# A change to a kernel

A Trainium2 kernel in raw Bass. Each change is traced through the code before it is run; then its result is given, and at the end why.

## The inputs

The reference program's inputs, by name, type and shape:

~~~text
x: float32 [3125, 128]
src: int32 [100000]
dst: int32 [100000]
edge_attr_16: float32 [100000, 16]
edge_attr_2: float32 [100000, 2]
edge_type_8: int32 [100000]
L0_gnn_W1: float32 [258, 128]
L0_gnn_b1: float32 [128]
L0_gnn_gamma: float32 [128]
L0_gnn_beta: float32 [128]
L0_gnn_W2: float32 [128, 128]
L0_gnn_b2: float32 [128]
L1_gnn_W: float32 [128, 128]
L1_gnn_b: float32 [128]
L1_gnn_gamma: float32 [128]
L1_gnn_beta: float32 [128]
L2_gnn_W1: float32 [8, 128, 128]
L2_gnn_root1: float32 [128, 128]
L2_gnn_b1: float32 [128]
L2_gnn_W2: float32 [8, 128, 128]
L2_gnn_root2: float32 [128, 128]
L2_gnn_b2: float32 [128]
L2_gnn_W3: float32 [8, 128, 128]
L2_gnn_root3: float32 [128, 128]
L2_gnn_b3: float32 [128]
L3_gnn_req_emb: float32 [1, 16]
L3_gnn_W1f: float32 [160, 128]
L3_gnn_b1f: float32 [128]
L3_gnn_W2f: float32 [128, 128]
L3_gnn_b2f: float32 [128]
L3_gnn_W1b: float32 [160, 128]
L3_gnn_b1b: float32 [128]
L3_gnn_W2b: float32 [128, 128]
L3_gnn_b2b: float32 [128]
L3_gnn_Wu: float32 [128, 128]
L3_gnn_bu: float32 [128]
L3_gnn_eps: float32 [1]
~~~

## The kernel

This version passes the check below. Parts that the changes do not touch are left out, as marked.

~~~python
import concourse.bass as bass
from concourse import mybir
from contextlib import ExitStack
F32, I32, BF16 = mybir.dt.float32, mybir.dt.int32, mybir.dt.bfloat16
ALU, ACT, AX = mybir.AluOpType, mybir.ActivationFunctionType, mybir.AxisListType
ds = bass.ds
N, F, E, R = 3125, 128, 100000, 8
P = 128
NW = -(-N // P)
NWP = NW + NW % 2
LAST = N - (NW - 1) * P
ACC = NW * P
B = 13
# ... lines 14 to 17 left out
TH = -(-(HALF // P + NW) // BODY) * BODY
T1 = 2 * TH
PS_, LS = 125, E // 125
PD, LD = 100, E // 100
PH = PD // 2
# ... lines 23 to 25 left out
CHUNK = 125
EPS = 1e-5
NKEY = NW * R
G0, G1 = 7, 6
NEG = -3.0e38
SIGNALS = {
# ... lines 32 to 46 left out
    "scatter_go": "(a place for a wait before scatters)",
# ... lines 48 to 71 left out
    "gather_go": "(a place for a wait before gathers)",
# ... lines 73 to 75 left out
    "gathered3": "rows of an odd batch, layer 1",
    "gathered4": "rows of an even batch, layer 2",
# ... lines 78 to 84 stand in the diff
    "onehot_turned": "transposed, in PSUM",
# ... lines 86 to 93 stand in the diff
    "c_in1": "c of an odd one",
    "scaled": "c times the batch norm's scale",
# ... lines 96 to 125 left out
        self.sem, self.n = ctx.enter_context(nc.semaphore(name)), 0
def signals(nc, ctx):
    return {name: Signal(nc, ctx, name) for name in SIGNALS}
def passed(S, **added):
    for name, k in added.items():
        S[name].n += k
class Chain:
    def __init__(self, eng, signal):
        self.eng, self.steps, self.sem, self.n = eng, signal, signal.sem, signal.n
# ... lines 135 to 146 left out
def over_w(ap, w):
    return ap.unsqueeze(1).to_broadcast([P, w, F])
# ... lines 149 to 160 left out
    def sb(self, name, shape, dt=F32):
        return self.ctx.enter_context(self.nc.sbuf_tensor(self.unique(name), shape, dt))
    def ps(self, name, shape, dt=F32):
        return self.ctx.enter_context(self.nc.psum_tensor(self.unique(name), shape, dt))
# ... lines 165 to 167 left out
    def __init__(self, nc, m, S, name, cols, transposed=False, py=None, pt=None, y_cols=None):
        self.nc, self.cols, self.transposed, self.S = nc, cols, transposed, S
# ... lines 170 to 173 left out
        self.py = m.ps(f"{name}_psum", [P, 2, -(-cols // 512) * 512]) if py is None else py
    def scalar(self, act, src, outs, l=0):
        nc, S = self.nc, self.S
# ... lines 177 to 205 left out
    def tensor(self, pe, ident, weight, per, l=0, extra=None):
        nc, S = self.nc, self.S
# ... lines 208 to 229 left out
    def sync(self, sp, table, per, l=0):
        S = self.S
# ... lines 232 to 239 left out
    def passed(self, per, calls=1):
        added = {"p_back": NWP, "p_made": NWP, "p_taken": per * NWP}
        if not self.transposed:
            added |= {"p_copied": NWP, "p_turned": NWP}
        if self.y is not None:
            added |= {"p_stored0": 8 * NWP, "p_stored1": 8 * NWP}
        passed(self.S, **{k: v * calls for k, v in added.items()})
# ... lines 247 to 249 left out
    n0 = step.n
    with v.Fori(0, NW) as b:
        step.n = n0 + b
        step(nc.vector.tensor_scalar(mask, win, col[0:parts, ds(b, 1)], 0.0, ALU.is_equal, ALU.add,
                                     accum_out=cnt[:, ds(b, 1)]))
    step.n = n0 + NW
def rank_edges(nc, v, step, win, ones, mask, cum, sel, col, base, pos, parts):
    n0 = step.n
    with v.Fori(0, NW) as b:
        step.n = n0 + b * 4
# ... lines 260 to 263 left out
    step.n = n0 + 4 * NW
def stage_setup(nc, S, top, front, d, K):
    K["rec0_sb"] = front.sb("rec0_sb", [PS_, LS, REC0])
    K["pos0"] = front.sb("pos0", [PS_, LS])
    K["win0"] = front.sb("win0", [PS_, LS])
    K["lo0"] = front.sb("lo0", [PS_, LS])
# ... lines 270 to 276 left out
    with Memory(nc) as m:
# ... lines 278 to 287 left out
        ones, mask, cum, sel = (work[:, i, :] for i in range(4))
# ... lines 289 to 303 left out
            sp.dma_start(K["X"][0:LAST, NW - 1, :], d["x"][(NW - 1) * P:N, :]).then_inc(x_in.sem, 16)
# ... lines 305 to 313 left out
        def _(pool):
            step = Chain(pool, S["pool_steps"])
            nc.gpsimd.memset(K["X"][:, :, :], 0.0).then_inc(zeroed.sem, 1)
# ... lines 317 to 328 left out
        def _(v):
            step = Chain(v, S["vector_steps"])
            col, row = K["col"], K["row"]
# ... lines 332 to 334 left out
            step(nc.vector.memset(K["pos0"][:, :], 0.0))
            v.wait_ge(S["iota_made"].sem, 3)
# ... lines 337 to 342 stand in the diff
            step(nc.vector.tensor_scalar(K["before_half"][:, :], K["before_half"][:, :], K["half1"][:, 0:1], None,
                                         ALU.is_equal))
# ... lines 345 to 348 left out
            step(nc.vector.tensor_scalar(K["valid"][:, NW - 1:NW], row[:, 0:1], float(LAST), None, ALU.is_lt))
            v.wait_ge(ids_in.sem, 32)
            win, rec = K["win0"][:, :], K["rec0_sb"]
# ... lines 352 to 358 left out
            step(nc.vector.tensor_tensor_scan(base[:, :], K["ones"][0:PS_, 0:NW], tot[0:PS_, :], -1.0,
                                              ALU.mult, ALU.add))
# ... lines 361 to 367 left out
            step(nc.vector.scalar_tensor_tensor(K["lo0"][:, :], win, -float(P), rec[:, :, 0], ALU.mult, ALU.add))
# ... lines 369 to 374 left out
            proj.tensor(pe, K["ident"], lambda c, e: K["W1ab"][:, c:e], 3)
            pe.wait_ge(S["window_counts"].sem, 1)
            nc.tensor.matmul(pref[0:PS_, 0:NW], K["before"][0:PS_, 0:PS_], cnt[:, :], start=True, stop=True)
            nc.tensor.matmul(pref[:, 64:64 + NW], K["ones"][0:PS_, :], cnt[:, :], start=True, stop=True)\
# ... lines 379 to 384 left out
    passed(S, ids_in=32, window_counts=1, prefix_ready=1, attrs_in=16, weights_in=16 * len(loads), iota_made=3, zeroed=2)
def tile_table(nc, step, K, tmp, tot, tiles, first_row, limit, tab):
# ... lines 387 to 390 left out
    ones = K["ones"][:, 0:NW]
# ... lines 392 to 408 left out
    step(v.tensor_scalar(tab[0:rows, 0, :], red[0:rows, 2, :], dd[0:rows, 0:1], float(limit), ALU.add, ALU.min))
    step(v.tensor_scalar(tab[0:rows, 1, :], red[0:rows, 0, :], float(P), None, ALU.mult))
# ... lines 411 to 417 stand in the diff
        srcI, dstI, typI, posI = (m.sb(n, [PD, LD], I32) for n in ("by_dst_src", "by_dst_dst", "by_dst_type", "pos1_i"))
        work = m.sb("by_dst_work", [PD, 5, LD])
        pos, lo, key, place = (m.sb(n, [PD, LD]) for n in ("pos1", "lo1", "key1", "place1"))
        attr = m.sb("attr_chunk", [PD, CHUNK, EAD])
        rec = m.sb("rec_chunk", [PD, CHUNK, REC1])
# ... lines 423 to 429 stand in the diff
               m.sb("tile_r", [P, 3, BODY]))
# ... lines 431 to 436 stand in the diff
        cps = m.ps("count_psum", [P, 2, 512])
        mps = m.ps("mean_psum", [P, 512])
        fps = m.ps("small_psum", [P, 512])
        block = m.block()
        ones, mask, cum, sel, win = (work[:, i, :] for i in range(5))
        @block.sync
        def _(sp):
            for t, name in ((dstI, "dst"), (typI, "edge_type_8"), (srcI, "src")):
                sp.dma_start(t[:, :], d[name].rearrange("(p t) -> p t", p=PD)).then_inc(S["ids_in"].sem, 16)
# ... lines 446 to 449 left out
            def body(i, first):
                if not first:
                    sp.wait_ge(S["rec_out"].sem, 48 * i)
                at = ds(i * CHUNK, CHUNK)
                sp.dma_start(attr[:, :, :], attrs[:, at, :]).then_inc(S["attrs_in"].sem, 16)
                sp.wait_ge(S["rec_made"].sem, 5 * i + 5)
                sp.dma_start(given[:, at, :], rec[:, :, :]).then_inc(S["rec_out"].sem, 16)
                for h in range(2):
                    sp.dma_start(halves[h][:, at, :], rec[h * PH:(h + 1) * PH, :, :]).then_inc(S["rec_out"].sem, 16)
            peeled(sp, LD // CHUNK, body)
            sp.wait_ge(S["rec_out"].sem, 48 * (LD // CHUNK))
# ... lines 461 to 513 left out
        def _(act):
            act.wait_ge(S["ids_in"].sem, S["ids_in"].n + 48)
            def body(i, first):
                if not first:
                    act.wait_ge(S["rec_out"].sem, 48 * i)
                at = ds(i * CHUNK, CHUNK)
# ... lines 520 to 525 left out
        def _(v):
            step = Chain(v, S["vector_steps"])
            col = K["col"]
# ... lines 529 to 545 left out
                step(nc.vector.tensor_tensor_scan(start, K["ones"][0:PD, 0:NW], tot[0:PD, h, :], float(first_row),
                                                  ALU.mult, ALU.add))
# ... lines 548 to 563 left out
            def dst_body(i, first):
                for k in range(COLS):
                    t = i * COLS + k
# ... lines 567 to 584 stand in the diff
            tile_table(nc, step, K, tmp, K["tot0"][:, :], T0, 0, E, tab[:, 0, :, :])
            for h in range(2):
# ... lines 587 to 589 left out
            v.wait_ge(S["counted"].sem, LD + LS)
            inv = K["inv_count"]
            step(nc.vector.tensor_copy(inv[:, :], cps[:, 0, 0:NKEY]))
# ... lines 593 to 599 stand in the diff
                step(nc.vector.tensor_reduce(red[:, i, :], big[:, :, :].rearrange("p w f -> p f w"), AX.X, ALU.add))
            v.wait_ge(S["attr_summed"].sem, 1)
            step(nc.vector.tensor_copy(ea_b[:, :], fps[0:2, P:2 * P]))
            nc.vector.tensor_tensor(red[:, 0, :], red[:, 0, :], red[:, 1, :], ALU.add).then_inc(S["mean_parts"].sem, 1)
            v.wait_ge(S["mean_ready"].sem, 1)
# ... lines 605 to 612 left out
        def _(pe):
# ... lines 614 to 616 left out
            nc.tensor.matmul(pref[:, 128:128 + NW], K["in_half1"][0:PD, :], cnt[:, :], start=True, stop=True)                .then_inc(S["prefix_ready"].sem, 1)
            nc.tensor.transpose(fps[:, 2 * P:3 * P], K["W_l1"][:, :], K["ident"][:, :]).then_inc(S["weight_turned"].sem, 1)
            nc.tensor.matmul(fps[0:2, P:2 * P], K["ea2_sum"][:, :], K["ones"][0:PS_, :], start=True, stop=True)                .then_inc(S["attr_summed"].sem, 1)
            pe.wait_ge(S["moved"].sem, 1)
            nc.tensor.matmul(fps[0:1, 0:1], flag[:, 1:2], K["ones"][0:PD, 0:1], start=True, stop=True)                .then_inc(S["moved_sum"].sem, 1)
            for j in range(2):
# ... lines 623 to 635 stand in the diff
            pe.wait_ge(S["mean_parts"].sem, 1)
            nc.tensor.matmul(mps[:, 0:F], K["ones"][:, :], red[:, 0, :], start=True, stop=False)
            nc.tensor.matmul(mps[:, 0:F], ea_b[:, :], K["W1c"][:, :], start=False, stop=True)                .then_inc(S["mean_ready"].sem, 1)
    passed(S, ids_in=48, window_counts=1, prefix_ready=1, attrs_in=16 * (LD // CHUNK), iota_made=1, mean_parts=1,
# ... lines 640 to 645 stand in the diff
    if isinstance(count, int) and count <= 0 and not (isinstance(base, int) and base + count > 0):
        return
    eng.wait_ge(signal.sem, signal.n + base + count)
# ... lines 649 to 658 left out
def clear_acc(nc, K, psum):
    for c in range(0, ACC, 512):
        last = nc.tensor.matmul(psum[:, c:c + 512], K["zeros"][:, 0:P], K["zeros"][:, :], start=True, stop=True)
# ... lines 662 to 676 left out
def stage_edge_mlp(nc, S, top, d, K):
# ... lines 678 to 691 stand in the diff
        bodies = T0 // BODY
        loc, tab = K["loc0"], K["tab0"]
        @block.sync
        def _(sp):
# ... lines 696 to 702 stand in the diff
        @block.gpsimd
        def _(pool):
            def batch(b, h, i):
                need(pool, S["c_made"], NG * (b - 1))
                need(pool, S["batch_ready"], b + 1)
                pool.sem_inc(S["gather_go"].sem, 1)
# ... lines 709 to 714 left out
        def _(v):
            step = Chain(v, S["vector_steps"])
            n0 = step.n
            def add(b, h, i):
                need(v, gathered[h], GATHERED * (i + 1))
                need(v, stored[h], 16 * i)
                for g, (s, e) in enumerate(GROUPS):
                    need(v, S["h_made"], NG * b + g + 1)
# ... lines 723 to 739 stand in the diff
                        last = nc.vector.tensor_scalar(oh[:, h, u, :], K["col"][:, 0:P], loc[:, ds(b * B + u, 1)], None,
                                                       ALU.is_equal)
                    last.then_inc(S["onehot_made"].sem, 1)
                if h:
# ... lines 744 to 753 stand in the diff
                .then_inc(S["var_made"].sem, 1)
            v.wait_ge(S["root_made"].sem, 1)
            step(nc.vector.reciprocal(scale[:, :], var))
            step(nc.vector.tensor_tensor(scale[:, :], scale[:, :], K["gamma0"][:, :], ALU.mult))
# ... lines 758 to 774 stand in the diff
                for g, (s, e) in enumerate(GROUPS):
                    need(act, S["onehot_turned"], NG * b + g + 1)
# ... lines 777 to 785 stand in the diff
            for s in stored:
# ... lines 787 to 791 left out
        def _(pe):
            def turn(b, h, g):
                s, e = GROUPS[g]
# ... lines 795 to 814 stand in the diff
                    if g + 1 < NG:
# ... lines 816 to 819 left out
                    for u in range(s, e):
                        o = ps_h[:, g % 2, (u - s) * F:(u - s + 1) * F]
                        nc.tensor.matmul(o, ohT[:, g % 2, (u - s) * P:(u - s + 1) * P], K["PNf"][:, ds(win[u], F)],
# ... lines 823 to 843 stand in the diff
        block = m.block()
        c_in = (S["c_in0"], S["c_in1"])
        bodies = T0 // BODY
# ... lines 847 to 853 stand in the diff
        @block.gpsimd
# ... lines 855 to 868 stand in the diff
                                        K["loc0"][:, ds(b * B, B)].unsqueeze(2).to_broadcast([P, B, P]),
                                        ALU.is_equal).then_inc(S["onehot_made"].sem, 1)
            batches(v, bodies, batch)
            nc.vector.memset(K["ST"][:, ACC:], 0.0)
            v.wait_ge(S["summed"].sem, S["summed"].n + 2 * bodies)
# ... lines 874 to 876 left out
        def _(act):
# ... lines 878 to 884 stand in the diff
            clear_acc(nc, K, acc)
            def batch(b, h, i):
                win = offsets(pe, K["tab0"], 1, b, (NW - 1) * P)
                need(pe, S["onehot_made"], b + 1)
                need(pe, S["messages_made"], b + 1)
                for u in range(B):
                    last = nc.tensor.matmul(acc[:, ds(win[u], P)], msg[:, h, u, :], oh[:, h, u, :], start=False,
                                            stop=True, skip_group_check=True)
                last.then_inc(S["summed"].sem, 1)
            batches(pe, bodies, batch)
    n = 2 * bodies
    passed(S, messages_made=n, summed=n, onehot_made=n)
def stage_nodes0(nc, S, top, d, K):
    with Memory(nc) as m:
# ... lines 899 to 901 left out
        Y = m.sb("Y0", [P, NWP, F])
# ... lines 903 to 905 left out
        X = K["X"][:, 0:NW, :]
        outs = [(slice(0, F), win_of(Y), None)]
        scale = lambda w: K["dinv"][:, ds(w, 1)]
# ... lines 909 to 931 left out
            p_tab.tensor(pe, K["ident"], lambda c, e: K["W_l1T"][:, :], 2)
            passed(S, p_back=-NWP, p_made=-NWP, p_taken=-NWP)
        @block.vector
        def _(v):
# ... lines 936 to 944 left out
            v.wait_ge(S["p_taken"].sem, S["p_taken"].n + NWP)
# ... lines 946 to 949 left out
            v.sem_inc(S["nodes_made"].sem, 1)
# ... lines 951 to 953 left out
    passed(S, weights_in=32, var_made=2, root_made=2, nodes_made=1)
def stage_gcn(nc, S, top, d, K):
# ... lines 956 to 971 stand in the diff
                off = offsets(sp, tab, 0, b, E + GAP)
                need(sp, slots_in[h], GATHERED * i)
                for u in range(B):
                    sp.dma_start(slots[:, ds(b * B + u, 1), :].rearrange("p o c -> p (o c)"),
                                 d["rec1"][ds(off[u], P), 0:REC0]).then_inc(slots_in[h].sem, 16)
            batches(sp, bodies, batch)
        @block.gpsimd
        def _(pool):
            def batch(b, h, i):
                need(pool, S["summed"], b - 1)
                need(pool, S["batch_ready"], b + 1)
                pool.sem_inc(S["gather_go"].sem, 1)
# ... lines 984 to 989 left out
        def _(v):
# ... lines 991 to 997 stand in the diff
                step(nc.vector.tensor_tensor(rel[:, :, :], rel[:, :, :], inv[:, h, :, :], ALU.mult))
                step(nc.vector.tensor_reduce(K["weight"][:, at], rel[:, :, :], AX.X, ALU.add))
            def batch(b, h, i):
                step.n = n0 + 4 * b - (0 if isinstance(b, int) and b == 0 else 3)
                at = ds(b * B, B)
# ... lines 1003 to 1005 left out
                step(nc.vector.tensor_tensor(loc[:, at], slots[:, at, 1], loc[:, at], ALU.subtract))
# ... lines 1007 to 1012 stand in the diff
                if not (isinstance(b, int) and b == 0):
# ... lines 1014 to 1017 left out
            v.wait_ge(S["summed"].sem, S["summed"].n + n)
            step(nc.vector.tensor_copy(K["ACC"][:, 0:ACC], acc[:, 0:ACC]))
            step.end()
# ... lines 1021 to 1032 stand in the diff
        def _(pe):
            clear_acc(nc, K, acc)
            def batch(b, h, i):
                win = offsets(pe, tab, 1, b, (NW - 1) * P)
                win_r = offsets(pe, tab, 2, b, (NW - 1) * R)
                def add(u):
                    return nc.tensor.matmul(acc[:, ds(win[u], F)], oh[:, h, u, :], rows[:, h, u, :], start=False,
# ... lines 1040 to 1062 stand in the diff
        rows = m.sb("rows_l1", [P, 3, F])
        part = m.sb("part_sums", [P, 2, F])
        ps = m.ps("node_psum", [P, 2, 512])
        block = m.block()
        X, V = K["X"][:, 0:NW, :], K["ACC"].rearrange("p (w f) -> p w f", f=F)
# ... lines 1068 to 1075 left out
        def _(v):
# ... lines 1077 to 1082 left out
            step(nc.vector.tensor_tensor(V, V, over_f(K["valid"][:, :], NW), ALU.mult))
            nc.vector.tensor_reduce(part[:, 0, :], V.rearrange("p w f -> p f w"), AX.X, ALU.add)\
                .then_inc(S["mean_parts"].sem, 1)
            v.wait_ge(S["mean_ready"].sem, S["mean_ready"].n + 1)
            step(nc.vector.tensor_scalar(part[:, 0, :], ps[:, 0, 0:F], 1.0 / N, None, ALU.mult))
            step(nc.vector.tensor_tensor(V, V, over_w(part[:, 0, :], NW), ALU.subtract))
            step(nc.vector.tensor_tensor(big[:, :, :], V, over_f(K["valid"][:, :], NW), ALU.mult))
            step(nc.vector.tensor_tensor(big[:, :, :], big[:, :, :], big[:, :, :], ALU.mult))
            nc.vector.tensor_reduce(part[:, 1, :], big[:, :, :].rearrange("p w f -> p f w"), AX.X, ALU.add)\
                .then_inc(S["mean_parts"].sem, 1)
            v.wait_ge(S["mean_ready"].sem, S["mean_ready"].n + 2)
# ... lines 1094 to 1106 left out
                pe.wait_ge(S["mean_parts"].sem, S["mean_parts"].n + i + 1)
                nc.tensor.matmul(ps[:, i, 0:F], K["ones"][:, :], part[:, i, :], start=True, stop=True)\
                    .then_inc(S["mean_ready"].sem, 1)
# ... lines 1110 to 1113 left out
    passed(S, weights_in=48, mean_parts=2, mean_ready=2, var_made=2, root_made=2)
# ... lines 1115 to 1121 left out
        idx = m.sb("rows", [P, 2, B], I32)
        oh = m.sb("onehot", [P, 2, B, P])
        rows = m.sb("Y_rows", [P, 2, B, F])
        st = m.sb("node_stats", [P, 2, NW])
        ps = m.ps("acc", [P, 4096])
        proj = Projection(nc, m, S, "p3", C, y_cols=R * F, py="later", pt="later")
        proj.py = ps[:, 0:3072].rearrange("p (k c) -> p k c", k=2)
# ... lines 1129 to 1131 left out
        bodies, n = T1 // BODY, 2 * (T1 // BODY)
        slots, loc, tab = K["slots1"], K["loc1"], K["tab1"]
# ... lines 1134 to 1172 left out
            step(nc.vector.tensor_copy(U[:, :, :], K["X"][:, :, :]))
# ... lines 1174 to 1181 left out
                                                   ALU.mult, ALU.add).then_inc(S["batch_ready"].sem, 1)
# ... lines 1183 to 1185 left out
                        last = nc.vector.tensor_scalar(oh[:, h, u, :], K["col"][:, 0:P], loc[:, t], K["weight"][:, t],
                                                       ALU.is_equal, ALU.mult)
# ... lines 1188 to 1190 left out
                v.wait_ge(S["summed"].sem, S["summed"].n + l * n + n)
# ... lines 1192 to 1205 left out
                proj.tensor(pe, K["ident"], lambda c, e: W[:, ds(l, 1), c:e].rearrange("p o c -> p (o c)"), 2, l)
# ... lines 1207 to 1215 left out
                    last.then_inc(S["summed"].sem, 1)
                batches(pe, bodies, batch)
    proj.passed(2, L)
    passed(S, weights_in=48 * L, batch_ready=L * n, onehot_made=L * n, summed=L * n, nodes_made=L + 1, var_made=1,
             root_made=1)
# ... lines 1221 to 1252 left out
            nc.vector.tensor_scalar(req[:, :], K["ones"][0:EAD, :], K["one"][0:EAD, 0:1], None, ALU.mult)\
# ... lines 1254 to 1262 left out
            proj.tensor(pe, K["ident"], lambda c, e: W[:, :], 1, extra=(K["ones"][0:1, :], const[0:1, :]))
# ... lines 1264 to 1267 left out
    passed(S, weights_in=16 * len(loads), zeroed=1)
def stage_directional(nc, S, top, d, K):
    with Memory(nc) as m:
        attr = m.sb("attr", [P, 2, B, EAD])
        attrT = m.sb("attrT", [P, 2, 2, P])
        idx = m.sb("rows", [P, 2, B], I32)
        oh = m.sb("onehot", [P, 2, B, P])
        rows = m.sb("T3_rows", [P, 2, B, F])
        msg = m.sb("messages", [P, 2, B, F])
        acc = m.ps("acc", [P, 4096])
        block = m.block()
        attr_in, gathered = (S["slots_in0"], S["slots_in1"]), (S["gathered6"], S["gathered7"])
        bodies, n = TH // BODY, 2 * (TH // BODY)
# ... lines 1281 to 1287 stand in the diff
                def batch(b, h, i):
                    off = offsets(sp, tab, 0, half * (TH // B) + b, E + GAP)
# ... lines 1290 to 1294 left out
        def _(pool):
            for half in range(2):
                def batch(b, h, i):
                    need(pool, S["c_made"], NG * (b - 1), half * NG * n)
                    need(pool, S["batch_ready"], b + 1, half * n)
                    pool.sem_inc(S["gather_go"].sem, 1)
# ... lines 1301 to 1306 left out
        def _(v):
            for half in range(2):
                nc.vector.memset(K["STf" if half == 0 else "STb"][:, ACC:], 0.0)
                def add(b, h, i):
                    need(v, gathered[h], GATHERED * (i + 1), half * GATHERED * bodies)
                    need(v, S["summed"], b - 1, half * n)
                    for g, (s, e) in enumerate(GROUPS):
                        need(v, S["h_made"], NG * b + g + 1, half * NG * n)
                        nc.vector.tensor_tensor(msg[:, h, s:e, :].rearrange("p t f -> p (t f)"),
                                                bank[:, 0:(e - s) * F],
                                                rows[:, h, s:e, :].rearrange("p t f -> p (t f)"), ALU.add)\
                            .then_inc(S["c_made"].sem, 1)
                def batch(b, h, i):
                    at = ds(half * TH + b * B, B)
                    need(v, gathered[h], GATHERED * i, half * GATHERED * bodies)
                    nc.vector.tensor_scalar(idx[:, h, :], slots[:, at, 0], 2.0, float(half), ALU.mult, ALU.add)\
                        .then_inc(S["batch_ready"].sem, 1)
# ... lines 1324 to 1328 left out
                    for u in range(B):
                        last = nc.vector.tensor_scalar(oh[:, h, u, :], K["col"][:, 0:P],
# ... lines 1331 to 1334 left out
                v.wait_ge(S["summed"].sem, S["summed"].n + (half + 1) * n)
# ... lines 1336 to 1338 left out
        def _(act):
            for half in range(2):
                def batch(b, h, i):
                    need(act, S["attr_turned"], b + 1, half * n)
                    for k, (s, e) in enumerate(PARTS):
                        w = (e - s) * EAD
                        last = nc.scalar.activation(attrT[0:w, h, k, :], bank[0:w, k * P:(k + 1) * P], ACT.Copy)
# ... lines 1346 to 1348 left out
                        nc.scalar.activation(msg[:, h, s:e, :], msg[:, h, s:e, :], ACT.Relu).then_inc(S["messages_made"].sem, 1)
# ... lines 1350 to 1358 left out
                    def add(g):
                        s, e = GROUPS[g]
                        need(pe, S["messages_made"], NG * b + g + 1, half * NG * n)
                        for u in range(s, e):
                            last = nc.tensor.matmul(acc[:, ds(win[u], P)], msg[:, h, u, :], oh[:, h, u, :], start=False,
                                                    stop=True, skip_group_check=True)
                        return last
# ... lines 1366 to 1371 left out
                    last.then_inc(S["attr_turned"].sem, 1)
# ... lines 1373 to 1385 left out
                    add(NG - 1).then_inc(S["summed"].sem, 1)
                batches(pe, bodies, batch)
    passed(S, summed=2 * n, c_made=2 * NG * n, messages_made=2 * NG * n)
def stage_output(nc, S, top, d, K, out):
    with Memory(nc) as m:
# ... lines 1391 to 1398 left out
        ps_h, ps_t, ps_o = (m.ps(n, [P, 2, 512]) for n in ("psum_h", "psum_hT", "psum_out"))
        block = m.block()
        X, Y25, hb25 = K["X"][:, 0:NW, :], Y[:, 0:NW, :], hb[:, 0:NW, :]
# ... lines 1402 to 1454 left out
                    nc.tensor.transpose(ps_t[:, k, 0:F], h[:, k, :], K["ident"][:, :]).then_inc(S["h_turned"].sem, 1)
# ... lines 1456 to 1464 left out
        def _(v):
# ... lines 1466 to 1470 left out
            step(nc.vector.tensor_tensor(hb25, over_f(K["deg_f"][:, :], NW), over_w(rows[:, 0, :], NW), ALU.mult))
# ... lines 1472 to 1483 left out
            v.wait_ge(S["out_taken"].sem, NWP)
# ... lines 1485 to 1487 left out
            v.sem_inc(S["output_made"].sem, 1)
            step.end()
def build(nc, d, out):
# ... lines 1491 to 1499 left out
    for g, T in ((0, T0), (1, T1)):
        d[f"tab{g}"] = nc.dram_tensor(f"scratch_tab{g}", [3, T], I32).ap()
    with Memory(nc) as top:
        S = signals(nc, top.ctx)
# ... lines 1504 to 1510 stand in the diff
            ("stat", [P, 1, F], F32), ("one", [P, 1], F32), ("dinv", [P, NWP], F32),
            ("tab0", [3, T0 // B * BP], I32), ("tab1", [3, T1 // B * BP], I32), ("loc0", [P, T0], F32), ("loc1", [P, T1], F32),
# ... lines 1513 to 1555 left out
~~~

## The check

Each version is built for the chip and then run in the instruction-level simulator with its race detector on. The run must end, and the outputs must be finite and agree with the reference within bounds. A version can fail by a data race, a semaphore race, a deadlock, NaN or inf, wrong values, a read of memory that it has not written, or a refusal by the build. The simulator fills memory that was never written with NaN and refuses most reads of bytes that still belong to an earlier tile.

## Change 1, to the kernel above

~~~diff
--- before.py
+++ after.py
@@ -78,7 +78,6 @@
     "gathered5": "rows of an odd batch, layer 2",
     "gathered6": "rows of an even batch, layer 3",
     "gathered7": "rows of an odd batch, layer 3",
-    "attr_copied": "a batch's attributes copied to a fixed place",
     "attr_turned": "transposed, in PSUM",
     "attr_back": "and in SBUF",
     "onehot_made": "one-hot matrices of a group or batch",
@@ -86,8 +85,8 @@
     "onehot_back": "and in SBUF",
     "h_made": "products of a group's tiles in PSUM",
     "c_made": "the gathered rows added to them",
-    "squared": "a group's squares",
-    "squares_added": "summed over their edges",
+    "squared": "squares of a batch",
+    "squares_added": "added to their sum",
     "c_stored0": "c of an even batch in DRAM",
     "c_stored1": "c of an odd batch",
     "c_in0": "c of an even batch loaded",
@@ -337,6 +336,8 @@
             step(nc.vector.tensor_scalar(K["before"][:, :], col[:, 0:P], row[:, 0:1], None, ALU.is_gt))
             nc.vector.tensor_scalar(K["ident"][:, :], col[:, 0:P], row[:, 0:1], None, ALU.is_equal)\
                 .then_inc(S["ident_made"].sem, 1)
+            step(nc.vector.tensor_copy(K["col_b"][:, :], col[:, :]))
+            step(nc.vector.tensor_copy(K["ident_b"][:, :], K["ident"][:, :]))
             step(nc.vector.tensor_scalar(K["half1"][:, :], row[:, 0:1], float(PH), None, ALU.is_ge))
             step(nc.vector.tensor_scalar(K["half0"][:, :], row[:, 0:1], float(PH), None, ALU.is_lt))
             step(nc.vector.tensor_scalar(K["before_half"][:, :], col[:, 0:P], float(PH), None, ALU.is_ge))
@@ -411,7 +412,6 @@
     step(v.tensor_scalar(tab[0:rows, 2, :], red[0:rows, 0, :], float(R), None, ALU.mult))
 def stage_sort(nc, S, top, front, d, K):
     COLS = 10
-    COUNTS = NKEY + NW
     with Memory(nc) as m:
         idx_ring = m.sb("scatter_rows", [P, COLS], I32)
         rec_ring = m.sb("scatter_recs", [P, COLS * REC1])
@@ -423,7 +423,7 @@
         cnt, base = m.sb("cnt1", [PD, NW]), m.sb("base1", [PD, NW])
         tot = m.sb("tot1", [P, 2, NW])
         ohl = m.sb("onehot_local", [P, COLS, P], BF16)
-        ohk = m.sb("onehot_key", [P, COLS, COUNTS], BF16)
+        ohk = m.sb("onehot_key", [P, COLS, NKEY], BF16)
         tab = m.sb("tile_rows", [P, 3, 3, BODY])
         tabI = m.sb("tile_rows_i", [P, 3, 3, BODY], I32)
         tmp = (m.sb("tile_i", [P, NW], I32), m.sb("tile_f", [P, 5, NW]), m.sb("tile_m", [P, BODY, NW - 1]),
@@ -431,6 +431,7 @@
         big = m.sb("mean_work", [P, NW, F])
         red = m.sb("mean_sum", [P, 2, F])
         ea_b = m.sb("attr_sum", [2, P])
+        rel_f = m.sb("counts_half0", [P, NKEY])
         flag, flagI = m.sb("flag", [PD, 2]), m.sb("flag_i", [1, 1], I32)
         zeroW = m.sb("zero_bf", [P, 512], BF16)
         pref = m.ps("prefix1_psum", [P, 512])
@@ -567,18 +568,17 @@
                     if not first:
                         v.wait_ge(S["counted"].sem, t - COLS + 1)
                     tt = ds(t, 1)
-                    nc.vector.tensor_scalar(ohl[0:PD, k, :], col[0:PD, 0:P], lo[:, tt], None, ALU.is_equal)                        .then_inc(S["onehots_made"].sem, 1)
-                    nc.vector.tensor_scalar(ohk[0:PD, k, 0:NKEY], col[0:PD, :], key[:, tt], None, ALU.is_equal)                        .then_inc(S["onehots_made"].sem, 1)
-                    nc.vector.tensor_scalar(ohk[0:PD, k, NKEY:], col[0:PD, 0:NW], win[:, tt],
-                                            K["half0"][0:PD, 0:1], ALU.is_equal, ALU.mult)                        .then_inc(S["onehots_made"].sem, 1)
+                    nc.vector.tensor_scalar(ohl[0:PD, k, :], K["col_b"][0:PD, 0:P], lo[:, tt], None, ALU.is_equal)
+                    nc.vector.tensor_scalar(ohk[0:PD, k, :], K["col_b"][0:PD, :], key[:, tt], None, ALU.is_equal)\
+                        .then_inc(S["onehots_made"].sem, 1)
             peeled(v, LD // COLS, dst_body)
             def src_body(i, first):
                 for k in range(COLS):
                     t = i * COLS + k
                     v.wait_ge(S["counted"].sem, LD + t - COLS + 1)
                     tt = ds(t, 1)
-                    nc.vector.tensor_scalar(ohl[0:PS_, k, :], col[0:PS_, 0:P], K["lo0"][:, tt], None, ALU.is_equal)                        .then_inc(S["onehots_made"].sem, 1)
-                    nc.vector.tensor_scalar(ohk[0:PS_, k, 0:NW], col[0:PS_, 0:NW], K["win0"][:, tt], None,
+                    nc.vector.tensor_scalar(ohl[0:PS_, k, :], K["col_b"][0:PS_, 0:P], K["lo0"][:, tt], None, ALU.is_equal)
+                    nc.vector.tensor_scalar(ohk[0:PS_, k, 0:NW], K["col_b"][0:PS_, 0:NW], K["win0"][:, tt], None,
                                             ALU.is_equal).then_inc(S["onehots_made"].sem, 1)
             peeled(v, LS // COLS, src_body)
             step(nc.vector.memset(tab[:, :, :, :], 0.0))
@@ -593,7 +593,8 @@
             step(nc.vector.tensor_reduce(K["deg"][:, :], inv[:, :].rearrange("p (w r) -> p w r", r=R), AX.X, ALU.add))
             step(nc.vector.tensor_scalar(inv[:, :], inv[:, :], 1.0, None, ALU.max))
             step(nc.vector.reciprocal(inv[:, :], inv[:, :]))
-            step(nc.vector.tensor_copy(K["deg_f"][:, :], cps[:, 0, NKEY:COUNTS]))
+            step(nc.vector.tensor_copy(rel_f[:, :], cps[:, 0, 256:256 + NKEY]))
+            step(nc.vector.tensor_reduce(K["deg_f"][:, :], rel_f[:, :].rearrange("p (w r) -> p w r", r=R), AX.X, ALU.add))
             step(nc.vector.tensor_copy(K["out_deg"][:, :], cps[:, 1, 0:NW]))
             for i, (t, n) in enumerate((("PN", "out_deg"), ("QN", "deg"))):
                 step(nc.vector.tensor_tensor(big[:, :, :], K[t][:, 0:NW, :], over_f(K[n][:, :], NW), ALU.mult))
@@ -623,13 +624,15 @@
                 nc.tensor.matmul(cps[:, j, :], zeroW[:, 0:P], zeroW[:, :], start=True, stop=True)
             def dst_body(i, first):
                 for k in range(COLS):
-                    pe.wait_ge(S["onehots_made"].sem, 3 * (i * COLS + k + 1))
-                    nc.tensor.matmul(cps[:, 0, 0:COUNTS], ohl[0:PD, k, :], ohk[0:PD, k, :], start=False, stop=True,
+                    pe.wait_ge(S["onehots_made"].sem, i * COLS + k + 1)
+                    nc.tensor.matmul(cps[:, 0, 0:NKEY], ohl[0:PD, k, :], ohk[0:PD, k, :], start=False, stop=True,
+                                     skip_group_check=True)
+                    nc.tensor.matmul(cps[:, 0, 256:256 + NKEY], ohl[0:PH, k, :], ohk[0:PH, k, :], start=False, stop=True,
                                      skip_group_check=True).then_inc(S["counted"].sem, 1)
             peeled(pe, LD // COLS, dst_body)
             def src_body(i, first):
                 for k in range(COLS):
-                    pe.wait_ge(S["onehots_made"].sem, 3 * LD + 2 * (i * COLS + k + 1))
+                    pe.wait_ge(S["onehots_made"].sem, LD + i * COLS + k + 1)
                     nc.tensor.matmul(cps[:, 1, 0:NW], ohl[0:PS_, k, :], ohk[0:PS_, k, 0:NW], start=False, stop=True,
                                      skip_group_check=True).then_inc(S["counted"].sem, 1)
             peeled(pe, LS // COLS, src_body)
@@ -640,6 +643,7 @@
              mean_ready=1)
 GROUPS = [(0, 4), (4, 7), (7, 10), (10, 13)]
 NG = len(GROUPS)
+PARTS = ((0, G0), (G0, B))
 GATHERED = 16 * B
 BANK7 = 7 * 512
 def need(eng, signal, count, base=0):
@@ -678,14 +682,15 @@
     with Memory(nc) as m:
         slots = m.sb("slots", [P, 2, B, REC0])
         idx = m.sb("rows", [P, 2, B], I32)
-        valid = m.sb("in_window", [P, 2, B])
-        oh = m.sb("onehot", [P, 2, B, P])
+        valid, row = m.sb("in_window", [P, B]), m.sb("row", [P, B])
+        oh = m.sb("onehot", [P, 2, B, P], BF16)
         ohT = m.sb("onehotT", [P, 2, 512])
         ea, eaT = m.sb("attr", [P, 2, 2 * B]), m.sb("attrT", [2 * B, 2, P])
         q = m.sb("Q_rows", [P, 2, B, F])
         c = m.sb("c", [P, 2, B * F])
-        sq = m.sb("c_squared", [P, 2, 512])
-        ps_t, ps_h = m.ps("psum_onehotT", [P, 2, 512]), m.ps("psum_h", [P, 2, 512])
+        sq = m.sb("c_squared", [P, 2, B * F])
+        total = m.sb("squares_sum", [P, B * F])
+        ps_t, ps_h = m.ps("psum_onehotT", [P, 2, 1024], BF16), m.ps("psum_h", [P, 2, 512])
         ps_e, ps_s = m.ps("psum_attrT", [P, 512]), m.ps("psum_squares", [P, 512])
         block = m.block()
         slots_in, gathered, stored = (S["slots_in0"], S["slots_in1"]), (S["gathered0"], S["gathered1"]), (S["c_stored0"], S["c_stored1"])
@@ -696,7 +701,6 @@
             def batch(b, h, i):
                 off = offsets(sp, tab, 0, b, E)
                 need(sp, S["batch_ready"], b - 1)
-                need(sp, S["attr_copied"], b - 1)
                 for u in range(B):
                     sp.dma_start(slots[:, h, u, :], d["rec0"][ds(off[u], P), :]).then_inc(slots_in[h].sem, 16)
             batches(sp, bodies, batch)
@@ -723,17 +727,26 @@
                     nc.vector.tensor_tensor(c[:, h, s * F:e * F], ps_h[:, g % 2, 0:(e - s) * F],
                                             q[:, h, s:e, :].rearrange("p t f -> p (t f)"), ALU.add)\
                         .then_inc(S["c_made"].sem, 1)
+            def add_squares(b, h):
+                need(v, S["squared"], b + 1)
+                need(v, S["squares_added"], b)
+                nc.vector.tensor_tensor(total[:, :], total[:, :], sq[:, h, :], ALU.add)\
+                    .then_inc(S["squares_added"].sem, 1)
             def batch(b, h, i):
-                step.n = n0 + b * 2
+                step.n = n0 + b * 4
                 at = ds(b * B, B)
                 need(v, slots_in[h], GATHERED * (i + 1))
                 need(v, gathered[h], GATHERED * i)
-                need(v, S["squares_added"], NG * (b - 1))
-                nc.vector.tensor_copy(idx[:, h, :], slots[:, h, :, 1])
+                need(v, S["attr_turned"], b - 1)
                 step(nc.vector.tensor_tensor(loc[:, at], slots[:, h, :, 0], loc[:, at], ALU.subtract))
-                step(nc.vector.tensor_scalar(valid[:, h, :], loc[:, at], 0.0, None, ALU.is_ge))
-                nc.vector.scalar_tensor_tensor(valid[:, h, :], loc[:, at], float(P), valid[:, h, :],
-                                               ALU.is_lt, ALU.mult).then_inc(S["batch_ready"].sem, 1)
+                step(nc.vector.tensor_scalar(valid[:, :], loc[:, at], 0.0, None, ALU.is_ge))
+                step(nc.vector.scalar_tensor_tensor(valid[:, :], loc[:, at], float(P), valid[:, :], ALU.is_lt, ALU.mult))
+                step(nc.vector.scalar_tensor_tensor(row[:, :], slots[:, h, :, 1], 1.0 - NWP * P, valid[:, :],
+                                                    ALU.add, ALU.mult))
+                nc.vector.tensor_scalar(idx[:, h, :], row[:, :], NWP * P - 1.0, None, ALU.add)
+                nc.vector.tensor_tensor(ea[:, h, :].rearrange("p (t c) -> p t c", c=2), slots[:, h, :, 2:4],
+                                        valid[:, :].unsqueeze(2).to_broadcast([P, B, 2]), ALU.mult)\
+                    .then_inc(S["batch_ready"].sem, 1)
                 for g, (s, e) in enumerate(GROUPS):
                     need(v, S["onehot_turned"], NG * (b - 2) + g + 1)
                     for u in range(s, e):
@@ -744,10 +757,20 @@
                     add(b - 1, 0, i)
                 elif not isinstance(i, int):
                     add(b - 1, 1, i - 1)
+                if not isinstance(i, int):
+                    add_squares(b - 2, h)
+            step(nc.vector.memset(total[:, :], 0.0))
+            n0 = step.n
             batches(v, bodies, batch)
-            add(2 * bodies - 1, 1, bodies - 1)
-            step.n = n0 + 2 * 2 * bodies
-            v.wait_ge(S["squares_added"].sem, NG * 2 * bodies)
+            last = 2 * bodies - 1
+            add(last, 1, bodies - 1)
+            add_squares(last - 1, 0)
+            add_squares(last, 1)
+            step.n = n0 + 4 * 2 * bodies
+            v.wait_ge(S["squares_added"].sem, 2 * bodies)
+            step(nc.vector.tensor_reduce(sq[:, 0, 0:F], total[:, :].rearrange("p (t f) -> p f t", f=F), AX.X, ALU.add))
+            v.sem_inc(S["mean_parts"].sem, 1)
+            v.wait_ge(S["mean_ready"].sem, S["mean_ready"].n + 1)
             var, scale = K["stat"][:, 0, :], K["scale"]
             step(nc.vector.tensor_scalar(K["one"][:, :], ps_s[:, 0:1], 1.0 / E, EPS, ALU.mult, ALU.add))
             nc.vector.tensor_scalar(var, K["ident"][:, :], K["one"][:, 0:1], None, ALU.mult)\
@@ -758,17 +781,7 @@
             step.end()
         @block.scalar
         def _(act):
-            def squares(b, h, g):
-                s, e = GROUPS[g]
-                need(act, S["c_made"], NG * b + g + 1)
-                need(act, S["squares_added"], NG * b + g - 1)
-                nc.scalar.activation(sq[:, g % 2, 0:(e - s) * F], c[:, h, s * F:e * F], ACT.Square)\
-                    .then_inc(S["squared"].sem, 1)
             def batch(b, h, i):
-                need(act, slots_in[h], GATHERED * (i + 1))
-                need(act, S["attr_turned"], b - 1)
-                nc.scalar.activation(ea[:, h, :].rearrange("p (t c) -> p t c", c=2), slots[:, h, :, 2:4], ACT.Copy)\
-                    .then_inc(S["attr_copied"].sem, 1)
                 need(act, S["attr_turned"], b + 1)
                 need(act, S["h_made"], NG * (b - 1))
                 nc.scalar.activation(eaT[:, h, :], ps_e[0:2 * B, 0:P], ACT.Copy).then_inc(S["attr_back"].sem, 1)
@@ -777,9 +790,9 @@
                     need(act, S["h_made"], NG * b + g - 1)
                     nc.scalar.activation(ohT[:, g % 2, 0:(e - s) * P], ps_t[:, g % 2, 0:(e - s) * P], ACT.Copy)\
                         .then_inc(S["onehot_back"].sem, 1)
-                    if g:
-                        squares(b, h, g - 1)
-                squares(b, h, NG - 1)
+                need(act, S["c_made"], NG * (b + 1))
+                need(act, S["squares_added"], b - 1)
+                nc.scalar.activation(sq[:, h, :], c[:, h, :], ACT.Square).then_inc(S["squared"].sem, 1)
                 act.dma_start(d["c"][ds(b, 1), :, :].rearrange("o p f -> (o p) f"), c[:, h, :])\
                     .then_inc(stored[h].sem, 16)
             batches(act, bodies, batch)
@@ -795,20 +808,12 @@
                 need(pe, S["onehot_made"], NG * b + g + 1)
                 need(pe, S["onehot_back"], NG * b + g - 1)
                 for u in range(s, e):
-                    last = nc.tensor.transpose(ps_t[:, g % 2, (u - s) * P:(u - s + 1) * P], oh[:, h, u, :], K["ident"][:, :])
+                    last = nc.tensor.transpose(ps_t[:, g % 2, (u - s) * P:(u - s + 1) * P], oh[:, h, u, :], K["ident_b"][:, :])
                 last.then_inc(S["onehot_turned"].sem, 1)
-            def squares(b, h, g):
-                s, e = GROUPS[g]
-                need(pe, S["squared"], NG * b + g + 1)
-                for u in range(s, e):
-                    last = nc.tensor.matmul(ps_s[:, 0:1], sq[:, g % 2, (u - s) * F:(u - s + 1) * F],
-                                            valid[:, h, u:u + 1], start=False, stop=True, skip_group_check=True)
-                last.then_inc(S["squares_added"].sem, 1)
-            nc.tensor.matmul(ps_s[:, 0:1], K["zeros"][:, 0:P], K["zeros"][:, 0:1], start=True, stop=True)
             def batch(b, h, i):
                 win = offsets(pe, tab, 1, b, (NW - 1) * P)
                 turn(b, h, 0)
-                need(pe, S["attr_copied"], b + 1)
+                need(pe, S["batch_ready"], b + 1)
                 need(pe, S["attr_back"], b)
                 nc.tensor.transpose(ps_e[0:2 * B, 0:P], ea[:, h, :], K["ident"][:, :]).then_inc(S["attr_turned"].sem, 1)
                 for g, (s, e) in enumerate(GROUPS):
@@ -823,21 +828,22 @@
                                          start=True, stop=False)
                         last = nc.tensor.matmul(o, eaT[:, h, :], K["w1c_wide"][:, u, :], start=False, stop=True)
                     last.then_inc(S["h_made"].sem, 1)
-                    if g:
-                        squares(b, h, g - 1)
-                squares(b, h, NG - 1)
             batches(pe, bodies, batch)
+            pe.wait_ge(S["mean_parts"].sem, S["mean_parts"].n + 1)
+            nc.tensor.matmul(ps_s[:, 0:1], sq[:, 0, 0:F], K["ones"][:, 0:1], start=True, stop=True)\
+                .then_inc(S["mean_ready"].sem, 1)
             pe.wait_ge(S["var_made"].sem, 1)
             pe.wait_ge(S["attr_back"].sem, 2 * bodies)
             nc.tensor.matmul(ps_e[:, 0:P], K["ones"][:, :], K["stat"][:, 0, :], start=True, stop=True)\
                 .then_inc(S["std_parts"].sem, 1)
     n = 2 * bodies
-    passed(S, batch_ready=n, attr_copied=n, slots_in0=GATHERED * bodies, slots_in1=GATHERED * bodies,
+    passed(S, batch_ready=n, mean_parts=1, mean_ready=1, slots_in0=GATHERED * bodies, slots_in1=GATHERED * bodies,
              gathered0=GATHERED * bodies, gathered1=GATHERED * bodies, c_made=NG * n, onehot_made=NG * n,
              onehot_turned=NG * n, onehot_back=NG * n, h_made=NG * n, attr_turned=n, attr_back=n, var_made=1, root_made=1)
 def stage_edge_sum(nc, S, top, d, K):
     with Memory(nc) as m:
         c = m.sb("c_in", [P, 2, B, F])
+        t = m.sb("normed", [P, 2, B, F])
         msg = m.sb("messages", [P, 2, B, F])
         oh = m.sb("onehot", [P, 2, B, P])
         acc = m.ps("acc", [P, 4096])
@@ -847,7 +853,7 @@
         @block.sync
         def _(sp):
             def batch(b, h, i):
-                need(sp, S["messages_made"], b - 1)
+                need(sp, S["scaled"], b - 1)
                 sp.dma_start(c[:, h, :, :].rearrange("p t f -> p (t f)"),
                              d["c"][ds(b, 1), :, :].rearrange("o p f -> (o p) f")).then_inc(c_in[h].sem, 16)
             batches(sp, bodies, batch)
@@ -855,14 +861,15 @@
         def _(pool):
             def batch(b, h, i):
                 need(pool, S["scaled"], b + 1)
-                nc.gpsimd.tensor_tensor(c[:, h, :, :], c[:, h, :, :], over_w(K["beta0"][:, :], B), ALU.add)\
+                nc.gpsimd.tensor_tensor(t[:, h, :, :], t[:, h, :, :], over_w(K["beta0"][:, :], B), ALU.add)\
                     .then_inc(S["shifted"].sem, 1)
             batches(pool, bodies, batch)
         @block.vector
         def _(v):
             def batch(b, h, i):
                 need(v, c_in[h], 16 * (i + 1))
-                nc.vector.tensor_tensor(c[:, h, :, :], c[:, h, :, :], over_w(K["scale"][:, :], B), ALU.mult)\
+                need(v, S["messages_made"], b - 1)
+                nc.vector.tensor_tensor(t[:, h, :, :], c[:, h, :, :], over_w(K["scale"][:, :], B), ALU.mult)\
                     .then_inc(S["scaled"].sem, 1)
                 need(v, S["summed"], b - 1)
                 nc.vector.tensor_tensor(oh[:, h, :, :], K["col"][:, 0:P].unsqueeze(1).to_broadcast([P, B, P]),
@@ -878,7 +885,7 @@
             def batch(b, h, i):
                 need(act, S["shifted"], b + 1)
                 need(act, S["summed"], b - 1)
-                nc.scalar.activation(msg[:, h, :, :], c[:, h, :, :], ACT.Relu).then_inc(S["messages_made"].sem, 1)
+                nc.scalar.activation(msg[:, h, :, :], t[:, h, :, :], ACT.Relu).then_inc(S["messages_made"].sem, 1)
             batches(act, bodies, batch)
         @block.tensor
         def _(pe):
@@ -956,16 +963,17 @@
     with Memory(nc) as m:
         idx = m.sb("rows", [P, 2, B], I32)
         oh = m.sb("onehot", [P, 2, B, P])
-        ohT = m.sb("onehotT", [P, 512])
+        ohb = m.sb("onehot_bf", [P, 2, B, P], BF16)
+        ohT = m.sb("onehotT", [P, G0 * P])
         rows = m.sb("H_rows", [P, 2, B, F])
         inv = m.sb("inv_rows", [P, 2, B, R])
         rel = m.sb("onehot_relation", [P, B, R])
-        acc = m.ps("acc", [P, 4096])
+        acc = m.ps("acc", [P, BANK7])
+        ps_t, ps_r = m.ps("psum_onehotT", [P, G0 * P], BF16), m.ps("psum_inv", [P, G0 * R])
         block = m.block()
         slots_in, gathered = (S["slots_in0"], S["slots_in1"]), (S["gathered2"], S["gathered3"])
         bodies, n = T1 // BODY, 2 * (T1 // BODY)
         slots, loc, tab = K["slots1"], K["loc1"], K["tab1"]
-        bank = acc[:, BANK7:BANK7 + 512]
         @block.sync
         def _(sp):
             def batch(b, h, i):
@@ -991,7 +999,7 @@
             step = Chain(v, S["vector_steps"])
             n0 = step.n
             def weights(b, h):
-                need(v, S["inv_back"], NG * (b + 1))
+                need(v, S["inv_back"], 2 * (b + 1))
                 at = ds(b * B, B)
                 step(nc.vector.tensor_tensor(rel[:, :, :], K["col"][:, 0:R].unsqueeze(1).to_broadcast([P, B, R]),
                                              slots[:, at, 2:3].to_broadcast([P, B, R]), ALU.is_equal))
@@ -1007,6 +1015,9 @@
                 v.sem_inc(S["batch_ready"].sem, 1)
                 need(v, S["summed"], b - 1)
                 for u in range(B):
+                    nc.vector.tensor_scalar(ohb[:, h, u, :], K["col_b"][:, 0:P], loc[:, ds(b * B + u, 1)], None,
+                                            ALU.is_equal)
+                for u in range(B):
                     last = nc.vector.tensor_scalar(oh[:, h, u, :], K["col"][:, 0:P], loc[:, ds(b * B + u, 1)], None,
                                                    ALU.is_equal)
                 last.then_inc(S["onehot_made"].sem, 1)
@@ -1021,12 +1032,12 @@
         @block.scalar
         def _(act):
             def batch(b, h, i):
-                for g, (s, e) in enumerate(GROUPS):
-                    need(act, S["onehot_turned"], NG * b + g + 1)
-                    nc.scalar.activation(ohT[:, 0:(e - s) * P], bank[:, 0:(e - s) * P], ACT.Copy)\
+                for g, (s, e) in enumerate(PARTS):
+                    need(act, S["onehot_turned"], 2 * b + g + 1)
+                    nc.scalar.activation(ohT[:, 0:(e - s) * P], ps_t[:, 0:(e - s) * P], ACT.Copy)\
                         .then_inc(S["onehot_back"].sem, 1)
-                    need(act, S["inv_picked"], NG * b + g + 1)
-                    nc.scalar.activation(inv[:, h, s:e, :].rearrange("p t r -> p (t r)"), bank[:, 0:(e - s) * R],
+                    need(act, S["inv_picked"], 2 * b + g + 1)
+                    nc.scalar.activation(inv[:, h, s:e, :].rearrange("p t r -> p (t r)"), ps_r[:, 0:(e - s) * R],
                                          ACT.Copy).then_inc(S["inv_back"].sem, 1)
             batches(act, bodies, batch)
         @block.tensor
@@ -1040,23 +1051,25 @@
                                             stop=True, skip_group_check=True)
                 need(pe, S["onehot_made"], b + 1)
                 need(pe, gathered[h], GATHERED * (i + 1))
-                for g, (s, e) in enumerate(GROUPS):
-                    need(pe, S["inv_back"], NG * b + g)
+                for g, (s, e) in enumerate(PARTS):
+                    need(pe, S["inv_back"], 2 * b + g)
                     for u in range(s, e):
-                        last = nc.tensor.transpose(bank[:, (u - s) * P:(u - s + 1) * P], oh[:, h, u, :], K["ident"][:, :])
+                        last = nc.tensor.transpose(ps_t[:, (u - s) * P:(u - s + 1) * P], ohb[:, h, u, :],
+                                                   K["ident_b"][:, :])
                     last.then_inc(S["onehot_turned"].sem, 1)
-                    for u in range(s, e - 1):
+                    for u in range(s, e - 3):
                         add(u)
-                    need(pe, S["onehot_back"], NG * b + g + 1)
+                    need(pe, S["onehot_back"], 2 * b + g + 1)
                     for u in range(s, e):
-                        last = nc.tensor.matmul(bank[:, (u - s) * R:(u - s + 1) * R], ohT[:, (u - s) * P:(u - s + 1) * P],
+                        last = nc.tensor.matmul(ps_r[:, (u - s) * R:(u - s + 1) * R], ohT[:, (u - s) * P:(u - s + 1) * P],
                                                 K["inv_count"][:, ds(win_r[u], R)], start=True, stop=True)
                     last.then_inc(S["inv_picked"].sem, 1)
-                    last = add(e - 1)
+                    for u in range(e - 3, e):
+                        last = add(u)
                 last.then_inc(S["summed"].sem, 1)
             batches(pe, bodies, batch)
     passed(S, slots_in0=GATHERED * bodies, slots_in1=GATHERED * bodies, batch_ready=n, onehot_made=n, summed=n,
-             onehot_turned=NG * n, onehot_back=NG * n)
+             onehot_turned=2 * n, onehot_back=2 * n)
 def stage_nodes1(nc, S, top, d, K):
     with Memory(nc) as m:
         big, st = m.sb("node_work", [P, NW, F]), m.sb("node_stats", [P, 2, NW])
@@ -1281,7 +1294,6 @@
         slots, loc, tab = K["slots1"], K["loc1"], K["tab1"]
         bank = acc[:, BANK7:BANK7 + 512]
         table = d["T3"].rearrange("n (k f) -> (n k) f", k=2)
-        PARTS = ((0, G0), (G0, B))
         @block.sync
         def _(sp):
             for half in range(2):
@@ -1504,7 +1516,7 @@
         K = {name: top.sb(name, shape, dt) for name, shape, dt in [
             ("X", [P, NWP, F], F32),
             ("col", [P, NKEY], F32), ("row", [P, 1], F32), ("tile_no", [P, BODY], F32),
-            ("ones", [P, P], F32), ("zeros", [P, 512], BF16), ("ident", [P, P], F32), ("before", [P, P], F32),
+            ("col_b", [P, NKEY], BF16), ("ident_b", [P, P], BF16), ("ones", [P, P], F32), ("zeros", [P, 512], BF16), ("ident", [P, P], F32), ("before", [P, P], F32),
             ("before_half", [P, P], F32), ("half0", [P, 1], F32), ("half1", [P, 1], F32),
             ("in_half0", [P, P], F32), ("in_half1", [P, P], F32), ("valid", [P, NW], F32),
             ("W_l1T", [P, F], F32), ("gamma0", [P, F], F32), ("beta0", [P, F], F32), ("scale", [P, F], F32),
~~~

### Trace

1. The diff in order.
 - SIGNALS: drops `attr_copied`, rewords `squared` and `squares_added`.
 - Setup: adds bf16 copies `col_b` [P,200] and `ident_b` [P,128].
 - Sort: `ohk` narrows to 200 columns, `rel_f` is new, there is one `onehots_made` per edge column, and a second matmul goes into `cps[:, 0, 256:456]`.
 - `PARTS` moves to module level.
 - Edge MLP: bf16 `oh` and `ps_t`, single `valid` and `row`, masked `idx` and `ea`, `sq` per batch, a running `total`, and one final matmul through `mean_parts`/`mean_ready`.
 - Edge sum: new `t` between `c` and `msg`.
 - GCN: `ohb`, `acc` cut to 3584 columns, `ps_t` and `ps_r` separate, two parts instead of four groups.
 - Directional: loses its local `PARTS`.
 - `build`: adds the two constants.

2. Setup. `ident` is written with an `ident_made` increment only, and `ident_b` reads it. Is that an unordered same-engine read? Between them stands `step(nc.vector.tensor_copy(K["col_b"]...))`. `Chain`'s body is left out, but its use shows an increment and a wait. The Trainium skill's PSUM page gives VectorE a strict FIFO queue, so the finished `col_b` copy implies a finished `ident`. Values up to 199 are exact in bf16, as are 0 and 1.

3. Sort counts. Dst tick t=0 raises `onehots_made` to 1 and PE waits for 0+0+1=1; the last dst tick gives LD=1000. First src tick: PE waits LD+1 and VectorE supplies it. `ohl` has no increment of its own, but the later `ohk` on the same queue has. Slot reuse: t=10 waits `counted` >= 1, and that increment is on the second matmul, behind the first. Src t=0 waits LD-9=991, which covers dst t=990, the last user of slot 0.

4. Sort values. `ohl[0:PH]` with PH=50 selects partitions 0..49, exactly `half0`. Summing the eight relation keys of a window gives that window's count, matching the old window one-hot times `half0`. Columns 256..455 lie inside bank 0 of `cps` (512 fp32), and the zeroing matmul with `start=True` wrote all 512 columns, so both regions have their bits set and accumulate. `rel_f` is copied before the reduction, each under `step`.

5. Edge MLP index path. For a valid edge, (s+1-3328)*1+3327 = s. For an invalid one it is 3327, the last row of 26*128. Is that row defined and harmless? `X` is memset to zero across all NWP windows, and `passed` adds `8 * NWP` to each of the two store signals, 16 for each store, so every window is projected and stored. The setup projection shows no `extra`, so the row is zero. The invalid one-hot is zero and `ea` is multiplied by `valid`, so c=0 and its square adds nothing. The definition of the gather table is left out.

6. Hazards on the vector side, b=2. Steps: loc, valid, valid, row = 4, matching `b * 4` and the final `4 * 2 * bodies`; `n0` is rebound after the `total` memset. `idx[:, 0]` waits `gathered[0]` for batch 0. `ea[:, 0]` waits `attr_turned` >= 1, batch 0's transpose. `valid` is now single: its next write follows the next batch's `loc` step, whose completion puts the prior `ea` read behind it. SP's `batch_ready` >= b-1 sits on the `ea` write, the last slot reader, so the lost `attr_copied` wait is replaced. PE likewise waits `batch_ready` >= b+1 before reading `ea`.

7. Squares. `add_squares` runs at b=2 for batch 0, b=3 for batch 1, through b=last for last-2, then twice after the loop: 2*bodies in all, the awaited value. ACT in batch b waits `c_made` >= 4(b+1), which VectorE produces in batch b+1 after needing, among others, `onehot_turned` of batch b-1 and `h_made` of b. Is there a cycle? In batch b+1 VectorE's `add_squares(b-1)` follows `add(b)` and needs ACT batch b-1 only. ACT's `squares_added` >= b-1 comes from VectorE batch b. PE batch b needs `onehot_back` of b, sent before ACT blocks. The chain moves. Last trip: `add(last)` runs first, releasing ACT's final square, and then the two final sums.

8. Does anything still protect `c[:, h]` from being rewritten while Square reads it? `stored` covers only the DMA. `add(b)` runs in VectorE batch b+1, after `add_squares(b-2)` in batch b waited `squared` >= b-1, hence Square(b-2) is complete. For the final `add(last)`, the in-loop `add_squares(last-2)` does it. `sq[:, h]` reuse is held by `squares_added` >= b-1.

9. Tail. `sq[:, 0, 0:F]` is rewritten after all `squares_added`; input `total` is disjoint from the output. `mean_parts` and `mean_ready` both stood at 1 after sort, so this stage waits 2 and 2, and `passed` adds one each for nodes1. The matmul gives per-feature totals in `ps_s[:, 0:1]`, the old layout.

10. bf16 transposes. `ps_t` [P,2,1024] bf16 is 2048 B per half, one bank each; PSUM uses 2+2+1+1=6 banks. Input, identity and output are all bf16, runs are even, and the ScalarE read is at aligned elements.

11. Edge sum. Batch b loads `c[h]` after `scaled` >= b-1. VectorE writes `t[h]` after `messages_made` >= b-1, so ACT has read batch b-2, which itself followed GpSimd's `shifted`. `msg` keeps its `summed` wait. `t` adds 13,312 B; the stage holds four such tensors, 53,248 B, beside `K`, whose sum cannot be formed.

12. GCN space in PSUM: `acc` 14,336 B, `ps_t` 7*128*2=1,792 B, `ps_r` 56*4=224 B; total 16,352 of 16,384. It fits only if raw tensors are packed by bytes; rounding each to a bank would need nine. The language's bank padding is stated for pools, and these are raw tensors. The remainder of 2,016 B in one bank suggests packing, but no printed line proves it.

13. GCN shared bank. PE transposes wait `inv_back` >= 2b+g, so ScalarE is finished with it. ScalarE reads `ps_t` while PE adds into `acc`, banks 0..6. PE writes `ps_r` only after `onehot_back`, and ScalarE reads it after `inv_picked`. No two engines meet there. `start=True` clears bits over the bank, not data, and nothing accumulates in it. `clear_acc` ends at column 3584, the tensor's end; adds reach 3200.

14. GCN coverage: part 0 adds u=0..3 then 4..6; part 1 adds 7..9 then 10..12; all 13. `ohb` reuse is behind `summed` >= b-1 and is published by the later `onehot_made`. `inv[:, h]`: PE's `onehot_made` >= b+1 implies that weights(b-2) ended on VectorE. `2 * n` in `passed` matches.

15. Unseen users of `attr_copied` cannot be excluded, but every printed use is gone. No fault follows from the printed lines. The riskiest new access is `c[:, h]` rewritten after Square, closed by `need(v, S["squared"], b + 1)` in `add_squares`. The residual risk is a build refusal over the last PSUM bank. The forecast is that it will pass.

Verdict before the run: it passes the check (chance of passing: 77 in 100).

### Result

The version was refused by the build.

~~~text
AssertionError: ran out of PSUM while allocating tensor psum_inv_154 (dt.float32[128, 56])
  line 1565, in kernel: build(nc, d, out)
  line 1543, in build: stage_gcn(nc, S, top, d, K)
  line 972, in stage_gcn: ps_t, ps_r = m.ps("psum_onehotT", [P, G0 * P], BF16), m.ps("psum_inv", [P, G0 * R])
  line 163, in ps: return self.ctx.enter_context(self.nc.psum_tensor(self.unique(name), shape, dt))
~~~

## Trying a fix

Step 12 names this fault. Line 972 asks for `psum_inv` after `acc` and `psum_onehotT`: seven banks and one, if each tensor is rounded to whole banks. `psum_inv`, [128, 56], would be a ninth. A repair must put both scratch results in one fp32 bank, four tiles at a time.

~~~diff
--- before.py
+++ after.py
@@ -965,10 +965,11 @@
         oh = m.sb("onehot", [P, 2, B, P])
         ohb = m.sb("onehot_bf", [P, 2, B, P], BF16)
-        ohT = m.sb("onehotT", [P, G0 * P])
+        ohT = m.sb("onehotT", [P, 512])
         rows = m.sb("H_rows", [P, 2, B, F])
         inv = m.sb("inv_rows", [P, 2, B, R])
         rel = m.sb("onehot_relation", [P, B, R])
         acc = m.ps("acc", [P, BANK7])
-        ps_t, ps_r = m.ps("psum_onehotT", [P, G0 * P], BF16), m.ps("psum_inv", [P, G0 * R])
+        ps_t = m.ps("psum_onehotT", [P, 512])
+        ps_r = ps_t
         block = m.block()
         slots_in, gathered = (S["slots_in0"], S["slots_in1"]), (S["gathered2"], S["gathered3"])
@@ -1000,5 +1001,5 @@
             n0 = step.n
             def weights(b, h):
-                need(v, S["inv_back"], 2 * (b + 1))
+                need(v, S["inv_back"], NG * (b + 1))
                 at = ds(b * B, B)
                 step(nc.vector.tensor_tensor(rel[:, :, :], K["col"][:, 0:R].unsqueeze(1).to_broadcast([P, B, R]),
@@ -1033,9 +1034,9 @@
         def _(act):
             def batch(b, h, i):
-                for g, (s, e) in enumerate(PARTS):
-                    need(act, S["onehot_turned"], 2 * b + g + 1)
+                for g, (s, e) in enumerate(GROUPS):
+                    need(act, S["onehot_turned"], NG * b + g + 1)
                     nc.scalar.activation(ohT[:, 0:(e - s) * P], ps_t[:, 0:(e - s) * P], ACT.Copy)\
                         .then_inc(S["onehot_back"].sem, 1)
-                    need(act, S["inv_picked"], 2 * b + g + 1)
+                    need(act, S["inv_picked"], NG * b + g + 1)
                     nc.scalar.activation(inv[:, h, s:e, :].rearrange("p t r -> p (t r)"), ps_r[:, 0:(e - s) * R],
                                          ACT.Copy).then_inc(S["inv_back"].sem, 1)
@@ -1052,13 +1053,13 @@
                 need(pe, S["onehot_made"], b + 1)
                 need(pe, gathered[h], GATHERED * (i + 1))
-                for g, (s, e) in enumerate(PARTS):
-                    need(pe, S["inv_back"], 2 * b + g)
+                for g, (s, e) in enumerate(GROUPS):
+                    need(pe, S["inv_back"], NG * b + g)
                     for u in range(s, e):
-                        last = nc.tensor.transpose(ps_t[:, (u - s) * P:(u - s + 1) * P], ohb[:, h, u, :],
-                                                   K["ident_b"][:, :])
+                        last = nc.tensor.matmul(ps_t[:, (u - s) * P:(u - s + 1) * P], ohb[:, h, u, :],
+                                                K["ident_b"][:, :], start=True, stop=True)
                     last.then_inc(S["onehot_turned"].sem, 1)
                     for u in range(s, e - 3):
                         add(u)
-                    need(pe, S["onehot_back"], 2 * b + g + 1)
+                    need(pe, S["onehot_back"], NG * b + g + 1)
                     for u in range(s, e):
                         last = nc.tensor.matmul(ps_r[:, (u - s) * R:(u - s + 1) * R], ohT[:, (u - s) * P:(u - s + 1) * P],
@@ -1070,5 +1071,5 @@
             batches(pe, bodies, batch)
     passed(S, slots_in0=GATHERED * bodies, slots_in1=GATHERED * bodies, batch_ready=n, onehot_made=n, summed=n,
-             onehot_turned=2 * n, onehot_back=2 * n)
+             onehot_turned=NG * n, onehot_back=NG * n)
 def stage_nodes1(nc, S, top, d, K):
     with Memory(nc) as m:
~~~

`acc` takes seven banks and the shared fp32 tensor the eighth. A matmul of `ohb` with `ident_b` gives the transpose in fp32, exact for 0 and 1. The waits on `onehot_back` and `inv_back` keep the two uses of the bank apart, and each group still adds all its tiles. All counts move to `NG`. The remaining risk lies in the stages whose run the refusal hid, above all races in the edge MLP. Chance of passing: 80 in 100.

The patched version passed the check.

The run confirms that eight banks suffice; the patched version was not run on a chip. The patch cures the fault but gives up the two parts and the bf16 transpose. "A repair must put both scratch results in one fp32 bank" is too strong: 2,016 B of bf16 and fp32 also fit one bank inside one allocation. In three-tile groups `range(s, e - 3)` is now empty. Moving the split back to `e - 1` in both loops of adds, untested, would restore that overlap; moved in the first loop alone, it would add tiles twice.

## Why change 1 failed

The rule that decides the case comes from the message: separate PSUM tensors are not packed by bytes. That each takes whole 2 KiB banks is likely, but the message prints no rounding unit. Before the change one allocation, `acc` as `[P, 4096]`, held the sums and the scratch bank, and `bank = acc[:, BANK7:BANK7 + 512]` was only a view, so nothing was left to round.

On a chip. The build refuses this version, so no program exists and nothing reaches a chip.

The trace in hindsight. Step 12 went wrong. It formed both sums, then held that the "remainder of 2,016 B in one bank suggests packing". That `ps_t` and `ps_r` together fit a bank says nothing about how the allocator places them.

The printed code pointed the other way. The fully printed `m.ps` shapes of the version before the change are whole banks, even where less is used. `ps_e` is `[P, 512]` while its uses are `[:, 0:P]`; `Projection` rounds with `-(-cols // 512) * 512`; small regions are cut by hand from one tensor, as with `fps`. `psum_onehotT` and `psum_inv` of `stage_gcn` were the first printed shapes to break that habit. Bank padding was also stated for pool tiles, a strong hint that step 12 set aside.

Step 15 named the refusal as the residual risk but ranked it too low. The order of waits in step 13 carries over to the patched version with `NG` in the counts, and there it matters more, because `ps_r` is the same tensor as `ps_t` and overwrites its first columns.

To carry over. When a change adds separately allocated PSUM tensors, by a split or otherwise, round each one that is live at the same time up to 2 KiB banks and count them against eight; a byte total under 16 KiB does not show that they fit.
